# A change to a kernel

A Trainium2 kernel in raw Bass. Each change is traced through the code before it is run; then its result is given, and at the end why.

## The inputs

The reference program's inputs, by name, type and shape:

~~~text
L0_attn_x: float32 [2, 1024, 128]
L0_attn_Wq: float32 [128, 128]
L0_attn_Wk: float32 [128, 128]
L0_attn_Wv: float32 [128, 128]
L0_attn_Wo: float32 [128, 128]
L0_attn_W_down_kv: float32 [128, 32]
L0_attn_W_up_k: float32 [32, 128]
L0_attn_W_up_v: float32 [32, 128]
L0_ffn_router_w: float32 [128, 8]
L0_ffn_w1: float32 [8, 128, 512]
L0_ffn_w2: float32 [8, 512, 128]
L1_attn_attn_norm_w: float32 [128]
L1_attn_Wq: float32 [128, 1024]
L1_attn_Wk: float32 [128, 1024]
L1_attn_Wv: float32 [128, 1024]
L1_attn_Wo: float32 [1024, 128]
L1_attn_attn_out_norm_w: float32 [128]
L1_attn_mlp_norm_w: float32 [128]
L1_attn_Wgate: float32 [128, 512]
L1_attn_Wup: float32 [128, 512]
L1_attn_Wdown: float32 [512, 128]
L1_ffn_router_w: float32 [8, 128]
L1_ffn_wg: float32 [8, 128, 512]
L1_ffn_wu: float32 [8, 128, 512]
L1_ffn_wd: float32 [8, 512, 128]
~~~

## The kernel

This version passes the check below. Parts that the changes do not touch are left out, as marked.

~~~python
from contextlib import ExitStack
import numpy as np
import concourse.bass as bass
from concourse import mybir
ALU = mybir.AluOpType
ACT = mybir.ActivationFunctionType
AX = mybir.AxisListType.X
F32 = mybir.dt.float32
BF16 = mybir.dt.bfloat16
I32 = mybir.dt.int32
P = 128
B, S, D = 2, 1024, 128
T = B * S
NT = T // P
# ... lines 15 to 17 left out
GH = 4
NG = B * H0 // GH
LAT = 32
SCALE0 = 1.0 / (np.sqrt(np.float32(D)) + np.float32(1e-8))
# ... lines 22 to 26 left out
TWO_ONES = float(np.array([0x3F803F80], np.uint32).view(np.float32)[0])
def load_stack(sp, dram, stack, group, half, loaded):
    for a in range(NPART):
        sp.dma_start(stack[a * NPART * HD:(a + 1) * NPART * HD, half, 0, :, :],
                     dram["parts"][0, half, group, a, :, :, :].unsqueeze(0).to_broadcast([NPART, HD, GH, S])
                     ).then_inc(loaded, 16)
    keys = dram["parts"][1, half, group, :, :, :, :].rearrange("k r h t -> (k r) h t")
    sp.dma_start(stack[0:KR, half, 1, :, :], keys.unsqueeze(0).to_broadcast([NPART, NPART * HD, GH, S])).then_inc(loaded, 16)
def host_constants():
    i = np.arange(S, dtype=np.float32)
    p = np.arange(P)
    c = np.float32(-DECAY)
    ramp = np.stack([np.exp(c * i), np.exp(-c * i)]).astype(np.float32)
    u = np.arange(2 * S - P)[None, :] - (S - P) - p[:, None]
    bound = (np.float32(CLAMP) * np.exp(-c * u.astype(np.float32))).astype(np.float32)
    rest = np.where(u > 0, np.exp(2 * c * u.astype(np.float32)), 1.0).astype(np.float32)
    ident = np.eye(P, dtype=np.float32)
    before = (p[:, None] < p[None, :]).astype(np.float32)
# ... lines 45 to 51 stand in the diff
    }
def attention_setup(nc, mem, dram, io):
    with ExitStack() as ctx:
        sb, ps, sem = tools(nc, ctx)
        wq, wk, wv = (sb(n, [P, D]) for n in ("wq", "wk", "wv"))
        wd, wu = sb("wd", [P, LAT]), sb("wu", [LAT, 2, D])
        wkv, wkv_t, l_t = sb("wkv", [P, D]), sb("wkv_t", [P, D]), sb("l_t", [LAT, P])
        w_qk, w_val = sb("w_qk", [P, 2, D]), sb("w_val", [P, D])
# ... lines 60 to 65 left out
        bank = [ps(f"setup{i}", [P, 512]) for i in range(8)]
# ... lines 67 to 76 left out
        block = ctx.enter_context(nc.Block())
# ... lines 78 to 140 left out
        def _(act):
# ... lines 142 to 146 left out
            for c in range(4):
                act.wait_ge(transposed, c + 1)
                act.copy(x_t[:, c * 512:(c + 1) * 512], bank[c][:, :]).then_inc(x_copied, 1)
# ... lines 150 to 154 left out
            def first_part(n):
                act.wait_ge(scaled, 2 * n + 2)
                act.copy(parts[:, n, 0, :], full[:, n % 2, :]).then_inc(part0, 1)
            def second_part(n):
                act.wait_ge(left1, n + 1)
                act.copy(parts[:, n, 1, :], left[:, n % 2, :]).then_inc(part1, 1)
# ... lines 161 to 164 left out
            for t in range(NT):
                if t % 4 == 0:
                    act.wait_ge(valued, t // 4 + 1)
                last = act.copy(
# ... lines 169 to 180 left out
        def _(pool):
            pool.memset(stack0[64:96, :, 1, :, :].bitcast(F32), TWO_ONES).then_inc(rows_set, 1)
        @block.vector
        def _(dve):
            dve.memset(ones[:, :], 1.0).then_inc(ones_in, 1)
            dve.wait_ge(weights_in, 6 * 16)
            dve.tensor_tensor(wkv[:, :], wk[:, :], wv[:, :], ALU.add).then_inc(kv_summed, 1)
# ... lines 188 to 232 left out
            dve.tensor_scalar(mem["clamps"][:, :], limits[:, 0:1], -1.0, 1.0, ALU.mult, ALU.add).then_inc(judged, 1)
def tools(nc, ctx, last=False):
# ... lines 235 to 241 left out
    def sb(name, shape, dt=F32):
        return ctx.enter_context(nc.sbuf_tensor(f"{name}_{stage}", shape, dt))
    def ps(name, shape, dt=F32):
        return ctx.enter_context(nc.psum_tensor(f"{name}_{stage}", shape, dt))
    def sem(name):
        taken.append(ctx.enter_context(nc.semaphore(f"{name}_{stage}")))
        return taken[-1]
# ... lines 249 to 260 left out
def attention_scores(nc, mem, dram):
    with ExitStack() as ctx:
        sb, ps, sem = tools(nc, ctx)
        NU = SB * GH + SB // 2
        HALF = S // 2
# ... lines 266 to 285 left out
        stacks_in = [[sem(f"stacks_in{half}_{i}") for i in range(3)] for half in range(2)]
# ... lines 287 to 292 left out
        weighted, o_copied, o_turned, o_inv, o_done = sem("weighted"), sem("o_copied"), sem("o_turned"), sem("o_inv"), sem("o_done")
        block = ctx.enter_context(nc.Block())
# ... lines 295 to 298 left out
        unit_at = {u: n for n, u in enumerate(units)}
        def first(g):
# ... lines 301 to 310 left out
        for n, (kind, tile, h) in enumerate(units):
# ... lines 312 to 319 left out
        def merge(begin, early):
# ... lines 321 to 323 left out
            for n, step in enumerate(steps):
# ... lines 325 to 332 left out
        orders = {(begin, early): merge(begin, early) for begin in (0, EARLY) for early in (0, EARLY)}
        finish_at = {key: key[0] + sum(kind == "row" for kind, _, _ in order[:order.index(("turn", 0, 0))])
                     for key, order in orders.items()}
        product_order = [(kind, tile) for kind, tile, half in schedule + tail if kind == "late" or (kind == "weigh" and half == 1)]
# ... lines 337 to 347 left out
        def _(sp):
            with sp.If(sp.value_load(mem["clamps"][0:1, 0:1], min_val=0, max_val=1) == 0):
                def load(g):
                    for half in range(2):
                        load_half(g, half)
                def load_half(g, half):
                    load_stack(sp, dram, stack[g.third], g.n, half, stacks_in[half][g.third])
                def store_neg(g):
                    sp.wait_ge(neg_copied, g.n + 1)
                    for half in range(2):
                        sp.dma_start(stack[g.third][KR:KR + NPART, half, 0, :, :].rearrange("k h (t c) -> k (h t) c", c=P),
# ... lines 359 to 379 left out
        def _(pe):
            with pe.If(pe.value_load(mem["clamps"][0:1, 0:1], min_val=0, max_val=1) == 0):
                def row_unit(g, n):
                    tile, h, part = n // (2 * GH), n // 2 % GH, n % 2
                    if n == 0:
                        pe.wait_ge(stacks_in[0][g.third], (g.round + (g.third != 0)) * LOADS * 16)
                        if not first(g):
                            pe.wait_ge(neg_copied, g.n)
                    if not (first(g) and n < 2):
                        pe.wait_ge(row_done, g.n * NA + n - 1)
                    pe.matmul(row[:, n % 2, :], stack[g.third][0:KR, 0, 0, h, tile * P:(tile + 1) * P],
                              stack[g.third][0:KR, 0, 1, h, part * HALF:(part + 1) * HALF],
                              start=True, stop=True).then_inc(row_ready, 1)
                def wide_row_unit(n):
# ... lines 394 to 396 left out
                    for part in range(2):
# ... lines 398 to 405 left out
                def column_unit(g, n):
# ... lines 407 to 413 left out
                    if kind == "tile":
                        at = tile * P
# ... lines 416 to 420 left out
                    else:
                        for c in range(2 * GH):
                            at, hh = (2 * tile + c // GH) * P, c % GH
# ... lines 424 to 426 left out
                def weigh(g, tile, part):
                    if tile == 0 and part == 0:
                        pe.wait_ge(v_staged, g.n + 1)
                        if not first(g):
                            pe.wait_ge(o_done, g.n)
# ... lines 432 to 482 left out
        def _(act):
            with act.If(act.value_load(mem["clamps"][0:1, 0:1], min_val=0, max_val=1) == 0):
                def finish(g):
# ... lines 486 to 488 left out
                    act.copy(o_t[:, :], out_ps[:, :]).then_inc(o_copied, 1)
# ... lines 490 to 509 left out
        def _(pool):
            with pool.If(pool.value_load(mem["clamps"][0:1, 0:1], min_val=0, max_val=1) == 0):
# ... lines 512 to 516 left out
                def body(g, nxt, before, after, begin, early):
# ... lines 518 to 522 left out
                    for n, (kind, tile, h) in enumerate(units):
                        if kind == "tile" and h == GH - 1:
                            at = tile * P
# ... lines 526 to 545 left out
        def _(dve):
            with dve.If(dve.value_load(mem["clamps"][0:1, 0:1], min_val=0, max_val=1) == 0):
                def row_unit(g, n):
                    tile, h, part = n // (2 * GH), n // 2 % GH, n % 2
                    dve.wait_ge(row_ready, g.n * NA + n + 1)
                    at = S - P - tile * P + part * HALF
                    dve.sem_inc(dve_passed, 1)
                    dve.tensor_tensor_reduce(junk[:, n % 2, :], row[:, n % 2, :], rest[:, at:at + HALF], 1.0, LOWEST,
                                             ALU.mult, ALU.max, top[:, 0, h, tile, part:part + 1]).then_inc(row_done, 1)
# ... lines 555 to 581 left out
                def finish(g):
                    dve.wait_ge(o_turned, g.n + 1)
                    out = out_ps[:, :].rearrange("p (t h r) -> p t h r", t=SB, h=GH)
                    if not first(g):
                        dve.wait_ge(o_done, g.n)
                    dve.reciprocal(recip[:, :, :], out[:, :, :, HD]).then_inc(o_inv, 1)
                    dve.wait_ge(o_inv, g.n + 1)
                    dve.tensor_tensor(o_src[:, g.n, :, :].rearrange("p t (h r) -> p t h r", r=HD), out[:, :, :, 0:HD],
                                      recip[:, :, :].unsqueeze(3).to_broadcast([P, SB, GH, HD]), ALU.mult).then_inc(o_done, 1)
# ... lines 591 to 609 left out
def attention_general(nc, mem, dram, io):
    with ExitStack() as ctx:
        sb, ps, sem = tools(nc, ctx)
# ... lines 613 to 618 left out
        loaded, tables, set_up, scored, steps, maxed, exped, turned, t_copied, weighted, done = (
            sem(n) for n in ("loaded", "tables", "set_up", "scored", "steps", "maxed", "exped", "turned", "t_copied",
# ... lines 621 to 623 left out
        block = ctx.enter_context(nc.Block())
# ... lines 625 to 639 left out
        def _(sp):
            with general(sp):
                sp.dma_start(bound[:, :], io["c_bound"]).then_inc(tables, 16)
                sp.wait_ge(tables, 16)
                with sp.Fori(0, NG) as g:
                  with sp.Fori(0, GH) as h:
                    hold(sp, done, g * (GH * SB) + h * SB + 1)
                    for a in range(NPART):
                        sp.dma_start(queries[a * NPART * HD:(a + 1) * NPART * HD, :],
                                     parts[0, 0, g, a, :, h, :].unsqueeze(0).to_broadcast([NPART, HD, S])).then_inc(loaded, 16)
                    sp.dma_start(keys[0:KR, :], parts[1, 0, g, :, :, h, :].rearrange("k r t -> (k r) t")
                                 .unsqueeze(0).to_broadcast([NPART, NPART * HD, S])).then_inc(loaded, 16)
# ... lines 652 to 674 left out
        def _(act):
            def body(g, h, shift, n):
                hold(act, maxed, n + 1)
                act.activation(prob[:, :], clean[:, :], ACT.Exp, bias=neg[:, 0:1], accum_out=denom[:, 0:1]).then_inc(exped, 1)
            with general(act):
                head_tiles(act, body)
        @block.vector
        def _(dve):
            def body(g, h, shift, n):
# ... lines 684 to 689 left out
                def at(table):
                    return table[:, bass.ds(shift * P, S)]
                dve.tensor_copy(clean[:, :], at(low)).then_inc(steps, 1)
# ... lines 693 to 706 left out
            with general(dve):
                dve.wait_ge(tables, 16)
                dve.tensor_scalar(low[:, :], bound[:, :], -1.0, None, ALU.mult).then_inc(set_up, 1)
                dve.wait_ge(set_up, 1)
# ... lines 711 to 723 left out
def attention_output(nc, mem, io):
    with ExitStack() as ctx:
        sb, ps, sem = tools(nc, ctx)
# ... lines 727 to 730 left out
        loaded, turned, copied, projected, added = (sem(n) for n in ("wo_in", "turned", "copied", "projected", "added"))
        stat_steps = sem("stat_steps")
        ident, o_src, x, y = mem["ident"], mem["o_src"], mem["x_tok"], mem["y"]
        block = ctx.enter_context(nc.Block())
        @block.sync
        def _(sp):
            sp.dma_start(wo[:, :], io["L0_attn_Wo"]).then_inc(loaded, 16)
            load_expert_weights(sp, mem, io, 0)
            sp.wait_ge(loaded, 16)
        @block.tensor
        def _(pe):
            pe.wait_ge(loaded, 16)
            for c in range(NT // 4 + 1):
                if c < NT // 4:
                    pe.wait_ge(ordered, c + 1)
                    if c >= 2:
                        pe.wait_ge(copied, c - 1)
                    for k in range(4):
                        last = pe.transpose(turned_ps[c % 2][:, k * P:(k + 1) * P], o_tok[:, 4 * c + k, :], ident[:, :])
                    last.then_inc(turned, 1)
                if c:
                    n = c - 1
                    pe.wait_ge(copied, n + 1)
                    if n >= 2:
                        pe.wait_ge(added, n - 1)
                    for k in range(4):
                        last = pe.matmul(out_ps[n % 2][:, k * P:(k + 1) * P], a_t[:, n % 2, k * P:(k + 1) * P],
                                         wo[:, :], start=True, stop=True)
                    last.then_inc(projected, 1)
        @block.scalar
        def _(act):
            for c in range(NT // 4):
                act.wait_ge(turned, c + 1)
                if c >= 2:
                    act.wait_ge(projected, c - 1)
                act.copy(a_t[:, c % 2, :], turned_ps[c % 2][:, :]).then_inc(copied, 1)
        @block.vector
        def _(dve):
            for c in range(NT // 4):
                b, t = 4 * c // SB, 4 * c % SB
                dve.tensor_copy(o_tok[:, 4 * c:4 * c + 4, :].rearrange("p t (g r) -> p g t r", r=GH * HD),
                                o_src[:, b * (NG // B):(b + 1) * (NG // B), t:t + 4, :]).then_inc(ordered, 1)
            step = Steps(dve, stat_steps)
            for c in range(NT // 4):
                dve.wait_ge(projected, c + 1)
                dve.tensor_tensor(y[:, 4 * c:4 * c + 4, :], x[:, 4 * c:4 * c + 4, :],
                                  out_ps[c % 2][:, :].rearrange("p (t d) -> p t d", d=D), ALU.add).then_inc(added, 1)
                dve.wait_ge(added, c + 1)
                statistics(dve, mem, step, range(4 * c, 4 * c + 4))
def layer_norm(nc, mem, out=None, io=None, weight=None):
    with ExitStack() as ctx:
        sb, ps, sem = tools(nc, ctx)
        mv = mem["mv"]
        var, std, inv = sb("var", [P, NT]), sb("std", [P, NT]), sb("inv", [P, NT])
        bank = [ps(f"norm_ps{i}", [P, 512]) for i in range(4)]
# ... lines 786 to 794 left out
        block = ctx.enter_context(nc.Block())
        @block.vector
        def _(dve):
            step = Steps(dve, steps)
            dve.tensor_scalar(var[:, :], mv[:, :, 1], EPS, None, ALU.add).then_inc(var_in, 1)
            dve.wait_ge(std_in, 1)
            step(dve.reciprocal(inv[:, :], std[:, :]))
            if weight is not None:
                step(dve.tensor_tensor(square[:, :], inv[:, :], inv[:, :], ALU.mult))
                step(dve.tensor_tensor(square[:, :], square[:, :], mv[:, :, 1], ALU.mult))
                dve.tensor_scalar(mean[:, :], square[:, :], EPS, None, ALU.add).then_inc(var_in, 1)
# ... lines 806 to 817 left out
        def _(act):
            act.wait_ge(var_in, 1)
            act.activation(std[:, :], var[:, :], ACT.Sqrt).then_inc(std_in, 1)
            if weight is not None:
                act.wait_ge(var_in, 2)
                act.activation(std2[:, :], mean[:, :], ACT.Sqrt).then_inc(std_in, 1)
            if out is None:
                for c in range(NT // 4):
                    act.wait_ge(turned, c + 1)
                    act.copy(target[:, c * 512:(c + 1) * 512], bank[c][:, :]).then_inc(copied, 1)
        if out is None:
            @block.tensor
            def _(pe):
                for t in range(NT):
                    pe.wait_ge(ready, t + 1)
                    last = pe.transpose(bank[t // 4][:, t % 4 * P:t % 4 * P + P], to_turn[:, t, :], ident[:, :])
                    if t % 4 == 3:
                        last.then_inc(turned, 1)
        if out is not None or weight is not None:
            @block.sync
            def _(sp):
                if weight is not None:
                    sp.dma_start(w_row[:, :], io[weight].rearrange("(a d) -> a d", a=1).to_broadcast([P, D])).then_inc(w_in, 16)
                    sp.wait_ge(w_in, 16)
                    return
                for c in range(4):
                    sp.wait_ge(normed, NT // 4 * (c + 1))
                    sp.dma_start(out.rearrange("b (t p) d -> p (b t) d", p=P)[:, 4 * c:4 * c + 4, :],
                                 x[:, 4 * c:4 * c + 4, :]).then_inc(stored, 16)
                sp.wait_ge(stored, 64)
# ... lines 848 to 852 left out
def route(nc, mem, io, layer):
# ... lines 854 to 857 left out
    with ExitStack() as ctx:
        sb, ps, sem = tools(nc, ctx)
# ... lines 860 to 863 left out
        before, ones = sb("before", [P, P], BF16), sb("ones", [P, P], BF16)
# ... lines 865 to 872 left out
        slot, own, is_kept, at, out_at = (sb(n, [P, NT]) for n in ("slot", "own", "is_kept", "at", "out_at"))
# ... lines 874 to 886 left out
        loaded, zeroed, set_up, routed, steps, exp_in, exped = (
# ... lines 888 to 893 left out
        block = ctx.enter_context(nc.Block())
        @block.sync
        def _(sp):
            sp.dma_start(before_f[:, :], io["c_before"]).then_inc(loaded, 16)
            sp.dma_start(order[:, :], io["c_order"]).then_inc(loaded, 16)
            sp.dma_start(number[:, :], io["c_number"]).then_inc(loaded, 16)
            sp.dma_start(token[:, :], io["c_token"]).then_inc(loaded, 16)
            if layer == 0:
                sp.dma_start(router[:, :], io["L0_ffn_router_w"]).then_inc(loaded, 16)
            else:
                sp.dma_start(router_e[:, :], io["L1_ffn_router_w"]).then_inc(loaded, 16)
            sp.wait_ge(set_up, 2)
            for r in range(0, rows, 4 * P):
                sp.dma_start(table[r:r + 4 * P, :].rearrange("(p k) d -> p k d", k=4), empty[:, :, :]).then_inc(zeroed, 16)
            for r in range(0, K * T, 4 * P):
                sp.dma_start(mem[f"results{layer}"][r:r + 4 * P, :].rearrange("(p k) d -> p k d", k=4),
                             empty[:, :, 0:D]).then_inc(cleared, 16)
            sp.wait_ge(zeroed, 16 * (rows // (4 * P)))
            sp.wait_ge(cleared, 16 * (K * T // (4 * P)))
        @block.tensor
        def _(pe):
            pe.wait_ge(loaded, 80)
# ... lines 916 to 934 left out
        def _(act):
            act.wait_ge(exp_in, 1)
            act.activation(e_x[:, :, :], left[:, :, :], ACT.Exp).then_inc(exped, 1)
            for k in range(K):
                act.copy(rows_x[k][:, :, 0:D], x[:, :, :]).then_inc(numbered, 1)
        def wide(a):
            return a.unsqueeze(2).to_broadcast([P, NT, E])
        def tiles(a):
            return a.unsqueeze(1).to_broadcast([P, NT, E])
        @block.vector
        def _(dve):
            step = Steps(dve, steps)
            dve.wait_ge(loaded, 80)
# ... lines 948 to 950 left out
            dve.memset(empty[:, :, 0:D], 0.0).then_inc(set_up, 1)
            dve.memset(empty[:, :, D:RW].bitcast(I32), 4 * T).then_inc(set_up, 1)
# ... lines 953 to 958 left out
            step(dve.tensor_reduce(denom[:, :], e_x[:, :, :], AX, ALU.add), dve.tensor_reduce(mx[:, :], e_x[:, :, :], AX, ALU.max))
# ... lines 960 to 967 left out
            if layer == 1:
                step(dve.scalar_tensor_tensor(left[:, :, :], pick[0][:, :, :], -2.0, e_x[:, :, :], ALU.mult, ALU.add))
# ... lines 970 to 972 left out
                step(dve.tensor_tensor(denom[:, :], prob1[:, :], prob2[:, :], ALU.add))
                step(dve.tensor_scalar(denom[:, :], denom[:, :], 1e-6, None, ALU.add))
# ... lines 975 to 977 left out
                step(dve.tensor_tensor(prod[:, :, :], pick[0][:, :, :], wide(prob1[:, :]), ALU.mult),
                     dve.tensor_tensor(left[:, :, :], pick[1][:, :, :], wide(prob2[:, :]), ALU.mult),
                     dve.tensor_tensor(same[:, :, :], pick[0][:, :, :], pick[1][:, :, :], ALU.add))
                step(dve.tensor_tensor(weight[:, :, :], prod[:, :, :], left[:, :, :], ALU.add))
                step(dve.scalar_tensor_tensor(weight[:, :, :], same[:, :, :], -1.0, weight[:, :, :], ALU.add, ALU.add))
                step(dve.memset(found[:, :], 0))
                for n in range(BITS // 2):
# ... lines 985 to 987 left out
                    step(dve.tensor_tensor(
                        reach[:, :, :, :], weight[:, :, :].unsqueeze(1).to_broadcast([P, 3, NT, E]),
                        cand[:, :, :].bitcast(F32).unsqueeze(2).to_broadcast([P, 3, NT, E]), ALU.is_ge))
                    with nc.allow_low_precision(reason="counts up to NT are exact"):
                        dve.tensor_reduce(counts[:, :, :], reach[:, :, :, :].rearrange("p c t e -> p c e t"),
                                          AX, ALU.add).then_inc(count_in, 1)
# ... lines 994 to 996 left out
                    with nc.allow_low_precision(reason="up to three times a power of two is exact"):
                        step(dve.tensor_reduce(added[:, :], holds[:, :, :].rearrange("p c e -> p e c"), AX, ALU.add))
# ... lines 999 to 1002 left out
                with nc.allow_low_precision(reason="counts up to NT are exact"):
                    dve.tensor_reduce(count[:, :], above[:, :, :].rearrange("p t e -> p e t"), AX, ALU.add).then_inc(count_in, 1)
                dve.wait_ge(count_out, BITS // 2 + 1)
                step(dve.tensor_scalar(room[:, :], count_ps[:, 0, :], -1.0, float(cap), ALU.mult, ALU.add))
            else:
                step(dve.tensor_copy(picked_b[:, :, :], pick[0][:, :, :]))
            def earlier(n):
# ... lines 1010 to 1013 left out
                while d < NT:
                    step(dve.tensor_tensor(b[:, d:NT, :], a[:, d:NT, :], a[:, 0:NT - d, :], ALU.add),
                         dve.tensor_copy(b[:, 0:d, :], a[:, 0:d, :]))
                    a, b, d = b, a, 2 * d
                step(dve.tensor_tensor(place[:, :, :], a[:, :, :], place_ps[:, :, :], ALU.add))
            earlier(0)
            if layer == 1:
                step(dve.tensor_tensor(fit[:, :, :], place[:, :, :], tiles(room[:, :]), ALU.is_lt))
                step(dve.tensor_tensor(fit[:, :, :], fit[:, :, :], picked_b[:, :, :], ALU.mult))
                step(dve.tensor_tensor(kept[:, :, :], fit[:, :, :], above[:, :, :], ALU.add))
                step(dve.tensor_copy(picked_b[:, :, :], kept[:, :, :]))
                earlier(1)
            for k in range(K):
                step(dve.tensor_tensor(prod[:, :, :], pick[k][:, :, :], place[:, :, :], ALU.mult))
                step(dve.tensor_reduce(slot[:, :], prod[:, :, :], AX, ALU.add))
                step(dve.tensor_tensor(prod[:, :, :], pick[k][:, :, :], tiles(number[:, :]), ALU.mult))
                step(dve.tensor_reduce(own[:, :], prod[:, :, :], AX, ALU.add))
                if layer == 0:
                    step(dve.tensor_scalar(is_kept[:, :], slot[:, :], float(cap), None, ALU.is_lt))
                else:
                    step(dve.tensor_tensor(prod[:, :, :], pick[k][:, :, :], kept[:, :, :], ALU.mult))
                    step(dve.tensor_reduce(is_kept[:, :], prod[:, :, :], AX, ALU.add))
                step(dve.tensor_scalar(slot[:, :], slot[:, :], float(cap - 1), None, ALU.min))
                step(dve.scalar_tensor_tensor(at[:, :], own[:, :], float(cap), slot[:, :], ALU.mult, ALU.add))
                step(dve.tensor_scalar(out_at[:, :], is_kept[:, :], -far, far, ALU.mult, ALU.add))
                step(dve.tensor_tensor(out_at[:, :], out_at[:, :], at[:, :], ALU.add))
                step(dve.tensor_copy(out_index[k][:, :], out_at[:, :]),
                     dve.tensor_scalar(rows_x[k][:, :, D].bitcast(I32), token[:, :], k * T, None, ALU.add),
# ... lines 1042 to 1044 left out
        def _(pool):
            pool.wait_ge(zeroed, 16 * (rows // (4 * P)))
            for k in range(K):
                pool.wait_ge(index_in, k + 1)
                pool.wait_ge(numbered, k + 1)
                for t in range(NT):
                    pool.indirect_dma_start(table[:, :], bass.IndirectOffsetOnAxis(out_index[k][:, t:t + 1], 0),
                                            rows_x[k][:, t, :], None, bounds_check=rows - 1, oob_is_err=False).then_inc(sent, 16)
            pool.wait_ge(sent, 16 * NT * K)
# ... lines 1054 to 1056 left out
def load_expert_weights(sp, mem, io, layer):
    names = expert_names(layer)
    up, down, loaded = mem["up_w"], mem["down_w"], mem[f"weights_in{layer}"]
    for j, name in enumerate(names[:-1]):
        sp.dma_start(up[:, j, :, :], io[f"L{layer}_ffn_{name}"].rearrange("e d f -> d e f")).then_inc(loaded, 16)
    sp.dma_start(down[:, :, :], io[f"L{layer}_ffn_{names[-1]}"].rearrange("e (c p) d -> p (e c) d", p=P)).then_inc(loaded, 16)
def experts(nc, mem, io, layer):
# ... lines 1064 to 1069 left out
    def pieces(e):
        at = e * cap
        while at < (e + 1) * cap:
            end = min((at // P + 1) * P, (e + 1) * cap)
            yield at // P, at % P, at % P + end - at
            at = end
    with ExitStack() as ctx:
        sb, ps, sem = tools(nc, ctx)
# ... lines 1078 to 1090 left out
        block = ctx.enter_context(nc.Block())
        @block.sync
        def _(sp):
            for c in range(chunks):
                sp.dma_start(rows_in[:, 4 * c:4 * c + 4, :],
                             table[4 * c * P:(4 * c + 4) * P, :].rearrange("(k p) d -> p k d", p=P)).then_inc(r_in[c], 16)
            if layer == 0:
                load_linear_weights(sp, mem, io)
            for c in range(chunks):
                sp.wait_ge(r_in[c], 16)
        @block.gpsimd
        def _(pool):
            for t in range(tiles):
                pool.wait_ge(out_in, ((t + 1) * P - 1) // cap + 1)
                pool.wait_ge(r_in[t // 4], 16)
                pool.indirect_dma_start(results[:, :], bass.IndirectOffsetOnAxis(rows_in[:, t, D:RW].bitcast(I32), 0),
                                        rows_out[:, t, :], None, bounds_check=K * T - 1, oob_is_err=False
                                        ).then_inc(mem[f"returned{layer}"], 16)
            pool.wait_ge(mem[f"returned{layer}"], 16 * tiles)
        @block.tensor
        def _(pe):
# ... lines 1112 to 1128 left out
            def down(e, k):
                found = list(pieces(e))
                if k < len(found):
                    tile, a, b = found[k]
                    at = tile * P + a - e * cap
# ... lines 1134 to 1137 left out
                    for c in range(FC):
                        last = pe.matmul(down_ps[e % 2][a:b, k, :], hidden[e % 2][:, c, at:at + b - a],
# ... lines 1140 to 1155 left out
        def _(act):
            for n in range(E * FC):
                e, c = n // FC, n % FC
                act.wait_ge(upped, n + 1)
                if layer == 0:
                    if c == 0 and e >= 2:
                        act.wait_ge(downed, e - 1)
                    act.activation(hidden[e % 2][:, c, :], up_ps[n % 2][0][:, 0:cap], ACT.Gelu_apprx_tanh).then_inc(h_in, 1)
                else:
                    if n >= 2:
                        act.wait_ge(h_in, n - 1)
                    act.activation(acted[:, n % 2, :], up_ps[n % 2][0][:, 0:cap], ACT.Silu).then_inc(acted_in, 1)
        @block.vector
        def _(dve):
# ... lines 1170 to 1180 left out
            def results_out(e):
                dve.wait_ge(downed, e + 1)
                for k, (tile, a, b) in enumerate(pieces(e)):
# ... lines 1184 to 1194 left out
def combine(nc, mem, io, layer):
    K = 1 + layer
    with ExitStack() as ctx:
        sb, ps, sem = tools(nc, ctx)
        got = [sb(f"got{k}", [P, NT, D]) for k in range(K)]
        loaded = [sem(f"got_in{c}") for c in range(NT // 4)]
# ... lines 1201 to 1203 left out
        block = ctx.enter_context(nc.Block())
        @block.sync
        def _(sp):
            for c in range(NT // 4):
                for k in range(K):
                    rows = mem[f"results{layer}"][k * T + 4 * c * P:k * T + (4 * c + 4) * P, :]
                    sp.dma_start(got[k][:, 4 * c:4 * c + 4, :], rows.rearrange("(t p) d -> p t d", p=P)).then_inc(loaded[c], 16)
        @block.vector
        def _(dve):
            if folding:
                scale_output_weights(dve, mem, folding)
            step = Steps(dve, stat_steps)
            for c in range(NT // 4):
                dve.wait_ge(loaded[c], K * 16)
                for k in range(K):
                    for t in range(4 * c, 4 * c + 4):
                        last = dve.scalar_tensor_tensor(y[:, t, :], got[k][:, t, :], gate[:, k, t:t + 1],
                                                        (x, y)[k][:, t, :], ALU.mult, ALU.add)
                    last.then_inc(summed, 1)
                    dve.wait_ge(summed, K * c + k + 1)
                statistics(dve, mem, step, range(4 * c, 4 * c + 4))
        if folding:
            @block.tensor
            def _(pe):
                fold_weights_products(pe, mem, folding)
            @block.scalar
            def _(act):
# ... lines 1231 to 1236 stand in the diff
        w_row = sb("w_row", [P, D])
        square, mean, std, inv = (sb(n, [P, NT]) for n in ("square", "mean", "std", "inv"))
        bank = [ps(f"rms_ps{i}", [P, 512]) for i in range(4)]
        loaded, steps, var_in, std_in, normed, turned, copied = (
            sem(n) for n in ("rms_loaded", "rms_steps", "rms_var", "rms_std", "rms_normed", "rms_turned", "rms_copied"))
        y, h_tok, h_t, ident, mv = mem["y"], mem["h_tok"], mem["h_t"], mem["ident"], mem["mv"]
        block = ctx.enter_context(nc.Block())
        @block.sync
        def _(sp):
            sp.dma_start(w_row[:, :], io[weight].rearrange("(a d) -> a d", a=1).to_broadcast([P, D])).then_inc(loaded, 16)
            sp.wait_ge(loaded, 16)
        @block.vector
        def _(dve):
            step = Steps(dve, steps)
            step(dve.tensor_tensor(square[:, :], mv[:, :, 0], mv[:, :, 0], ALU.mult))
            step(dve.tensor_scalar(square[:, :], square[:, :], EPS, None, ALU.add))
            dve.tensor_tensor(mean[:, :], square[:, :], mv[:, :, 1], ALU.add).then_inc(var_in, 1)
            dve.wait_ge(std_in, 1)
            step(dve.reciprocal(inv[:, :], std[:, :]))
            dve.wait_ge(loaded, 16)
            for t in range(NT):
                dve.scalar_tensor_tensor(h_tok[:, t, :], y[:, t, :], inv[:, t:t + 1], w_row[:, :],
                                         ALU.mult, ALU.mult).then_inc(normed, 1)
        @block.scalar
        def _(act):
            act.wait_ge(var_in, 1)
            act.activation(std[:, :], mean[:, :], ACT.Sqrt).then_inc(std_in, 1)
            for c in range(NT // 4):
                act.wait_ge(turned, c + 1)
                act.copy(h_t[:, c * 512:(c + 1) * 512], bank[c][:, :]).then_inc(copied, 1)
        @block.tensor
        def _(pe):
            for t in range(NT):
                pe.wait_ge(normed, t + 1)
                last = pe.transpose(bank[t // 4][:, t % 4 * P:t % 4 * P + P], h_tok[:, t, :], ident[:, :])
                if t % 4 == 3:
                    last.then_inc(turned, 1)
def load_linear_weights(sp, mem, io):
    loaded = mem["linear_in"]
    for n in "qkv":
        sp.dma_start(mem[f"w_{n}"][:, :, :], io["L1_attn_W" + n].rearrange("d (h e) -> d h e", h=H1)).then_inc(loaded, 16)
    sp.dma_start(mem["w_o"][:, :, :], io["L1_attn_Wo"].rearrange("(h e) d -> e h d", h=H1)).then_inc(loaded, 16)
    sp.dma_start(mem["norm_w"][:, :], io["L1_attn_attn_out_norm_w"].rearrange("(d a) -> d a", a=1)).then_inc(loaded, 16)
# ... lines 1280 to 1289 left out
def fold_weights_products(pe, mem, fold):
    turn_ps, fold_ps, turned_w = fold["turn_ps"], fold["fold_ps"], fold["turned_w"]
    pe.wait_ge(mem["linear_in"], 80)
    for h in range(H1 + 1):
        if h < H1:
            if h >= 2:
                pe.wait_ge(fold["t_copied"], h - 1)
            for k, n in enumerate("qkv"):
# ... lines 1298 to 1308 left out
def fold_weights_copies(act, mem, fold):
    a_w, vm_w = mem["a_w"], mem["vm_w"]
    for h in range(H1 + 1):
        if h < H1:
            act.wait_ge(fold["turned"], h + 1)
            if h >= 2:
                act.wait_ge(fold["folded"], h - 1)
            act.copy(fold["turned_w"][:, h % 2, :, :], fold["turn_ps"][h % 2][:, :, :]).then_inc(fold["t_copied"], 1)
        if h:
            g = h - 1
            act.wait_ge(fold["folded"], g + 1)
            act.copy(a_w[:, g, :], fold["fold_ps"][g % 2][:, 0, :])
            act.copy(vm_w[:, g, 0:D], mem["w_v"][:, g, :])
            act.copy(vm_w[:, g, D:2 * D], fold["fold_ps"][g % 2][:, 1, :]).then_inc(fold["f_copied"], 1)
# ... lines 1323 to 1342 stand in the diff
            sem(n) for n in ("la_o", "squared", "la_steps", "root_in", "root_out", "la_scaled", "y_in"))
        x, y, h_t, h_tok, a_w, vm_w = (mem[n] for n in ("x_tok", "y", "h_t", "h_tok", "a_w", "vm_w"))
        block = ctx.enter_context(nc.Block())
        HH = H1 // 2
        STEPS = 6
        def summed_at(n):
            return n * STEPS + 1
        @block.sync
        def _(sp):
            sp.dma_start(causal[:, :], io["c_causal"]).then_inc(loaded, 16)
            sp.dma_start(mem["w_gate"][:, :], io["L1_attn_Wgate"]).then_inc(mem["mlp_in"], 16)
            sp.dma_start(mem["w_up"][:, :], io["L1_attn_Wup"]).then_inc(mem["mlp_in"], 16)
# ... lines 1355 to 1368 stand in the diff
                for h in range(H1):
                    if h % HH == 0 and n:
                        pe.wait_ge(m_copied, 2 * (n - 1) + h // HH + 1)
                    last = pe.matmul(work[h // HH][:, h % HH, :], a_w[:, h, :], h_t[:, n * P:(n + 1) * P], start=True, stop=True)
# ... lines 1373 to 1405 stand in the diff
                    last = pe.matmul(outs[h // 2][:, h % 2, :], mixed[:, h, :], vm_w[:, h, :], start=True, stop=True)
                if half == 1:
                    last.then_inc(o_done, 1)
            for n in range(NT):
                queries(n)
                if n:
                    project(n - 1, 0)
                attend(n)
                if n:
                    project(n - 1, 1)
                gather(n)
                mix(n)
            project(NT - 1, 0)
            project(NT - 1, 1)
        @block.scalar
        def _(act):
            def root(n):
                act.wait_ge(root_in, n + 1)
                act.activation(std[:, n % 2, :], mean[:, n % 2, :], ACT.Sqrt).then_inc(root_out, 1)
            for n in range(NT):
# ... lines 1426 to 1432 stand in the diff
                    if n > 1:
                        act.wait_ge(steps, summed_at(n - 2))
                    for k in range(4):
                        last = act.activation(squares[:, 2 * k:2 * k + 2, :], outs[k][:, :, 0:D], ACT.Square)
                    last.then_inc(squared, 1)
                for half in range(2):
# ... lines 1439 to 1445 stand in the diff
            act.wait_ge(steps, summed_at(NT - 2))
            for k in range(4):
                last = act.activation(squares[:, 2 * k:2 * k + 2, :], outs[k][:, :, 0:D], ACT.Square)
            last.then_inc(squared, 1)
            root(NT - 1)
        @block.vector
        def _(dve):
# ... lines 1453 to 1473 stand in the diff
                dve.tensor_scalar(mean[:, n % 2, :], mean[:, n % 2, :], 1.0 / P, EPS, ALU.mult, ALU.add).then_inc(root_in, 1)
                dve.wait_ge(root_out, n + 1)
                step(dve.reciprocal(inv[:, n % 2, :], std[:, n % 2, :]))
                for k in range(4):
                    last = dve.tensor_tensor(heads[:, 2 * k:2 * k + 2, :], outs[k][:, :, D:2 * D],
                                             inv[:, n % 2, 2 * k:2 * k + 2].unsqueeze(2).to_broadcast([P, 2, D]), ALU.mult)
                last.then_inc(scaled, 1)
                dve.wait_ge(scaled, n + 1)
                step(dve.tensor_reduce(total[:, :], heads[:, :, :].rearrange("p h d -> p d h"), AX, ALU.add))
                step(dve.tensor_tensor(y[:, n, :], total[:, :], x[:, n, :], ALU.add))
                statistics(dve, mem, step, [n])
            for n in range(NT):
                mask(n)
                add_up(n)
# ... lines 1488 to 1490 left out
def gated_mlp(nc, mem, io):
    FC = F0 // P
    with ExitStack() as ctx:
        sb, ps, sem = tools(nc, ctx)
# ... lines 1495 to 1500 left out
        x, y, h_t = mem["x_tok"], mem["y"], mem["h_t"]
        around = sem("m_around")
        block = ctx.enter_context(nc.Block())
        NB = T // 512
        @block.tensor
        def _(pe):
# ... lines 1507 to 1516 left out
            for b in range(NB):
                for c in range(FC):
# ... lines 1519 to 1521 left out
                    for j, w in enumerate((w_gate, w_up)):
                        last = pe.matmul(up_ps[n % 2][j][:, :], w[:, c * P:(c + 1) * P], h_t[:, b * 512:(b + 1) * 512],
# ... lines 1524 to 1529 left out
        def _(act):
            for n in range(NB * FC):
                act.wait_ge(upped, n + 1)
                if n >= 2:
                    act.wait_ge(h_in, n - 1)
                act.activation(acted[:, n % 2, :], up_ps[n % 2][0][:, :], ACT.Silu).then_inc(acted_in, 1)
        @block.vector
        def _(dve):
            step = Steps(dve, stat_steps)
            dve.tensor_tensor(y[:, :, :], y[:, :, :], x[:, :, :], ALU.add).then_inc(around, 1)
            dve.wait_ge(around, 1)
            for b in range(NB + 1):
                if b < NB:
                    for c in range(FC):
                        n = b * FC + c
                        dve.wait_ge(acted_in, n + 1)
                        if b >= 2:
                            dve.wait_ge(downed, b - 1)
                        dve.tensor_tensor(hidden[:, b % 2, c, :], acted[:, n % 2, :], up_ps[n % 2][1][:, :], ALU.mult).then_inc(h_in, 1)
                if b:
                    dve.wait_ge(downed, b)
                    dve.tensor_tensor(y[:, 4 * b - 4:4 * b, :], y[:, 4 * b - 4:4 * b, :], down_ps[(b - 1) % 2][:, :, :], ALU.add).then_inc(added, 1)
                    dve.wait_ge(added, b)
                    statistics(dve, mem, step, range(4 * b - 4, 4 * b))
def two_layers(nc, io, out):
    with ExitStack() as ctx:
        sb, ps, sem = tools(nc, ctx, last=True)
# ... lines 1557 to 1572 left out
        mem.update(stats=sb("stats", [P, NT, 6]), mv=sb("mv", [P, NT, 2]))
        with ExitStack() as layer:
            sb, ps, sem = tools(nc, layer)
            mem.update(v_src=sb("v_src", [P, NG, SB, 32]), o_src=sb("o_src", [P, NG, SB, 32]), rest=sb("rest", [P, 2 * S - P]))
            with ExitStack() as scores:
                sb0, _, _ = tools(nc, scores)
# ... lines 1579 to 1583 left out
            mem.update({f"w_{n}": sb(f"w_{n}", [P, H1, P]) for n in "qkvo"}, norm_w=sb("norm_w", [P, 1]))
# ... lines 1585 to 1588 left out
            mem.update(a_w=sb("a_w", [P, H1, D]), vm_w=sb("vm_w", [P, H1, 2 * D]))
            combine(nc, mem, io, 0)
            mem.update(h_tok=sb("h_tok", [P, NT, D]), h_t=sb("h_t", [P, T]))
# ... lines 1592 to 1603 left out
def kernel(**inputs):
# ... lines 1605 to 1614 left out
    out = nc.dram_tensor("out_0_dram", (B, S, D), _mybir.dt.float32, kind="ExternalOutput").ap()
# ... lines 1616 to 1618 left out
~~~

## The check

Each version is built for the chip and then run in the instruction-level simulator with its race detector on. The run must end, and the outputs must be finite and agree with the reference within bounds. A version can fail by a data race, a semaphore race, a deadlock, NaN or inf, wrong values, a read of memory that it has not written, or a refusal by the build. The simulator fills memory that was never written with NaN and refuses most reads of bytes that still belong to an earlier tile.

## Change 1, to the kernel above

~~~diff
--- before.py
+++ after.py
@@ -45,7 +45,7 @@
     return {
         "c_ramp": np.ascontiguousarray(np.broadcast_to(ramp[None], (P, 2, S))),
         "c_bound": bound, "c_rest": rest, "c_ident": ident, "c_before": before,
-        "c_causal": (p[:, None] <= p[None, :]).astype(np.float32),
+        "c_causal": (p[:, None] % HC <= np.arange(HC)[None, :]).astype(np.float32),
         "c_order": np.ascontiguousarray(np.broadcast_to(np.arange(E, 0, -1, dtype=np.float32), (P, E))),
         "c_token": (np.arange(NT, dtype=np.int32)[None, :] * P + p[:, None].astype(np.int32)),
         "c_number": np.ascontiguousarray(np.broadcast_to(np.arange(E, dtype=np.float32), (P, E))),
@@ -1231,6 +1231,7 @@
                 fold_weights_copies(act, mem, folding)
 H1 = 8
 NC1 = S // P
+HC = P // 2
 def rms_norm(nc, mem, io, weight):
     with ExitStack() as ctx:
         sb, ps, sem = tools(nc, ctx)
@@ -1323,20 +1324,19 @@
 def linear_attention(nc, mem, io):
     with ExitStack() as ctx:
         sb, ps, sem = tools(nc, ctx)
-        chunk_t = [sb(f"chunk_t{i}", [P, P]) for i in range(2)]
-        chunk_k = [sb(f"chunk_k{i}", [P, D]) for i in range(2)]
         sums = [sb(f"sums{i}", [P, D]) for i in range(2)]
+        sums_half = sb("sums_half", [P, D])
         query = sb("query", [P, H1, P])
-        scores = sb("scores", [P, H1, P])
+        scores = sb("scores", [P, H1, HC])
         mixed = sb("mixed", [P, H1, P])
-        causal = sb("causal", [P, P])
+        causal = sb("causal", [P, HC])
         squares = sb("squares", [P, H1, D])
         mean, std, inv = sb("o_mean", [P, 2, H1]), sb("o_std", [P, 2, H1]), sb("o_inv", [P, 2, H1])
         heads = sb("heads", [P, H1, D])
         total = sb("heads_sum", [P, D])
         work = [ps(f"work{i}", [P, 4, P]) for i in range(4)]
         outs = [ps(f"outs{i}", [P, 2, 2 * D]) for i in range(4)]
-        loaded, set_up, staged = sem("la_loaded"), sem("la_set"), sem("staged")
+        loaded = sem("la_loaded")
         q_done, q_copied, s_done, s_copied = sem("q_done"), sem("q_copied"), sem("s_done"), sem("s_copied")
         m_done, m_copied, g_done, g_copied = sem("m_done"), sem("m_copied"), sem("g_done"), sem("g_copied")
         o_done, squared, steps, root_in, root_out, scaled, y_in = (
@@ -1355,14 +1355,6 @@
             sp.dma_start(mem["w_down"][:, :, :], io["L1_attn_Wdown"].rearrange("(c p) d -> p c d", p=P)).then_inc(mem["mlp_in"], 16)
             load_expert_weights(sp, mem, io, 1)
             sp.wait_ge(loaded, 16)
-        @block.gpsimd
-        def _(pool):
-            for n in range(NT):
-                c = n % 2
-                if n >= 2:
-                    pool.wait_ge(o_done, n - 1)
-                pool.tensor_copy(chunk_t[c][:, :], h_t[:, n * P:(n + 1) * P]).then_inc(staged, 1)
-                pool.tensor_copy(chunk_k[c][:, :], h_tok[:, n, :]).then_inc(staged, 1)
         @block.tensor
         def _(pe):
             def queries(n):
@@ -1373,33 +1365,34 @@
                     if h % HH == HH - 1:
                         last.then_inc(q_done, 1)
             def attend(n):
-                c = n % 2
-                pe.wait_ge(staged, 2 * n + 2)
-                for half in range(2):
-                    pe.wait_ge(q_copied, 2 * n + half + 1)
-                    if n:
-                        pe.wait_ge(g_copied, n)
-                    pe.matmul(work[2 + half][:, :, :], chunk_t[c][:, :], query[:, half * HH:(half + 1) * HH, :],
-                              start=True, stop=True).then_inc(s_done, 1)
+                pe.wait_ge(q_copied, 2 * n + 2)
+                for part in range(2):
+                    at = n * P + part * HC
+                    last = pe.matmul(work[2][part * HC:(part + 1) * HC, :, :].rearrange("p a (b q) -> p (a b) q", q=HC),
+                                     h_t[:, at:at + HC], query[:, :, part * HC:(part + 1) * HC], start=True, stop=True)
+                last.then_inc(s_done, 1)
+            def gather(n):
+                if n:
+                    pe.wait_ge(g_copied, 2 * n)
+                pe.matmul(work[3][:, 0, :], h_tok[0:HC, n, :], h_tok[0:HC, n, :], start=True, stop=True)
+                pe.matmul(work[3][:, 1, :], h_tok[:, n, :], h_tok[:, n, :], start=True, stop=True).then_inc(g_done, 1)
             def mix(n):
-                c = n % 2
-                for half in range(2):
-                    pe.wait_ge(s_copied, 2 * n + half + 1)
-                    first = n % NC1 == 0
-                    last = pe.matmul(work[half][:, :, :], chunk_k[c][:, :], scores[:, half * HH:(half + 1) * HH, :],
-                                     start=True, stop=first)
-                    if not first:
-                        pe.wait_ge(g_copied, n)
-                        last = pe.matmul(work[half][:, :, :], sums[(n - 1) % 2][:, :], query[:, half * HH:(half + 1) * HH, :],
-                                         start=False, stop=True)
-                    last.then_inc(m_done, 1)
-            def gather(n):
-                pe.wait_ge(s_copied, 2 * n + 1)
-                pe.matmul(work[2][:, 0, :], chunk_k[n % 2][:, :], chunk_k[n % 2][:, :], start=True, stop=True).then_inc(g_done, 1)
+                pe.wait_ge(s_copied, n + 1)
+                first = n % NC1 == 0
+                into = [work[part][:, :, :].rearrange("p a (b q) -> p (a b) q", q=HC) for part in range(2)]
+                for part in range(2):
+                    last = pe.matmul(into[part], h_tok[part * HC:(part + 1) * HC, n, :],
+                                     scores[part * HC:(part + 1) * HC, :, :], start=True, stop=(first and part == 0))
+                    if first and part == 0:
+                        last.then_inc(m_done, 1)
+                if not first:
+                    pe.matmul(into[0], sums[(n - 1) % 2][:, :], query[:, :, 0:HC], start=False, stop=True).then_inc(m_done, 1)
+                pe.wait_ge(g_copied, 2 * n + 1)
+                pe.matmul(into[1], sums_half[:, :], query[:, :, HC:P], start=False, stop=True).then_inc(m_done, 1)
             def project(n, half):
                 for h in range(half * HH, (half + 1) * HH):
                     if h % HH == 0:
-                        pe.wait_ge(m_copied, 2 * n + h // HH + 1)
+                        pe.wait_ge(m_copied, 2 * n + 2)
                         if n and half == 0:
                             pe.wait_ge(scaled, n)
                             pe.wait_ge(squared, n)
@@ -1426,7 +1419,7 @@
                 for half in range(2):
                     act.wait_ge(q_done, 2 * n + half + 1)
                     if n:
-                        act.wait_ge(m_done, 2 * (n - 1) + half + 1)
+                        act.wait_ge(m_done, 2 * n)
                     act.copy(query[:, half * HH:(half + 1) * HH, :], work[half][:, :, :]).then_inc(q_copied, 1)
                 if n:
                     act.wait_ge(o_done, n)
@@ -1439,7 +1432,8 @@
                     act.wait_ge(m_done, 2 * n + half + 1)
                     if n:
                         act.wait_ge(o_done, n)
-                    act.copy(mixed[:, half * HH:(half + 1) * HH, :], work[half][:, :, :]).then_inc(m_copied, 1)
+                    act.copy(mixed[:, :, half * HC:(half + 1) * HC],
+                             work[half][:, :, :].rearrange("p a (b q) -> p (a b) q", q=HC)).then_inc(m_copied, 1)
                     if n and half == 0:
                         root(n - 1)
             act.wait_ge(o_done, NT)
@@ -1453,21 +1447,21 @@
             step = Steps(dve, steps)
             dve.wait_ge(loaded, 16)
             def mask(n):
-                for half in range(2):
-                    dve.wait_ge(s_done, 2 * n + half + 1)
-                    if n:
-                        dve.wait_ge(m_done, 2 * (n - 1) + half + 1)
-                    dve.tensor_tensor(scores[:, half * HH:(half + 1) * HH, :], work[2 + half][:, :, :],
-                                      causal[:, :].unsqueeze(1).to_broadcast([P, HH, P]), ALU.mult).then_inc(s_copied, 1)
-            def add_up(n):
-                dve.wait_ge(g_done, n + 1)
+                dve.wait_ge(s_done, n + 1)
                 if n:
                     dve.wait_ge(m_done, 2 * n)
-                if n % NC1 == 0:
-                    dve.tensor_copy(sums[n % 2][:, :], work[2][:, 0, :]).then_inc(g_copied, 1)
-                else:
-                    dve.wait_ge(g_copied, n)
-                    dve.tensor_tensor(sums[n % 2][:, :], sums[(n - 1) % 2][:, :], work[2][:, 0, :], ALU.add).then_inc(g_copied, 1)
+                dve.tensor_tensor(scores[:, :, :], work[2][:, :, :].rearrange("p a (b q) -> p (a b) q", q=HC),
+                                  causal[:, :].unsqueeze(1).to_broadcast([P, H1, HC]), ALU.mult).then_inc(s_copied, 1)
+            def add_up(n):
+                if n:
+                    dve.wait_ge(m_done, 2 * n)
+                    dve.wait_ge(g_copied, 2 * n)
+                dve.wait_ge(g_done, n + 1)
+                for part, into in enumerate((sums_half, sums[n % 2])):
+                    if n % NC1 == 0:
+                        dve.tensor_copy(into[:, :], work[3][:, part, :]).then_inc(g_copied, 1)
+                    else:
+                        dve.tensor_tensor(into[:, :], sums[(n - 1) % 2][:, :], work[3][:, part, :], ALU.add).then_inc(g_copied, 1)
             def finish(n):
                 dve.wait_ge(squared, n + 1)
                 step(dve.tensor_reduce(mean[:, n % 2, :], squares[:, :, :], AX, ALU.add))
~~~

### Trace

1. Hunks in order.
   - `c_causal` becomes [128, 64], keyed on `p % HC`. `HC = P // 2` = 64 is added after `NC1`.
   - `chunk_t`, `chunk_k`, `set_up` and `staged` go. `sums_half` [128, 128] comes. `scores` and `causal` shrink to a last size of 64.
   - The gpsimd block goes.
   - `attend` writes `work[2]` as two partition halves with one `s_done`. `gather` writes `work[3]` columns 0:128 and 128:256. `mix` splits by query half over `work[0]` and `work[1]`. `project` waits for `m_copied` 2n+2.
   - On the scalar engine, the query copy waits for `m_done` 2n, and `mixed` is filled by query halves.
   - On the vector engine, `mask` is one instruction and `add_up` makes two `g_copied` increments.

2. Constants. `HC` is read inside `host_constants`, whose body runs at call time. The call itself is in a left-out part. `p[:, None] % HC <= np.arange(HC)[None, :]` gives [128, 64] because `%` binds tighter than `<=`. Row 70 is 6, so it keeps queries 6..63. The DMA `causal[:, :]` from `io["c_causal"]` therefore has matching shapes, provided the unseen declaration takes its shape from the array.

3. Removed copies. Is `h_tok` or `h_t` complete before the tensor engine reads it directly? Both come from `layer_norm`, an earlier block. The removed gpsimd block read them with no wait of its own, so the block boundary already carried that order. In the printed lines nothing here writes either one. Every wait on `staged` (`pe.wait_ge(staged, 2 * n + 2)`) and every use of `chunk_*` is gone with the block.

4. `attend` operands. The stationary operand `h_t[:, at:at+64]` is [128, 64], so 64 output partitions. The moving operand `query[:, :, part*64:...]` is [128, 8, 64] = 512 columns. The output `work[2][64:128]`, viewed as (a b) q, has a step 128 and b step 64 with count 2, which merges into step 64, count 8: one contiguous 2 KiB bank. The output starts at 0 and 64, legal column tiles. The Trainium skill's PSUM page lets different column tiles share a bank on disjoint partitions. `start=True` on part 1 clears only bits, and only in its own quadrants.

5. `attend` order. Can attend(n) overwrite `work[2]` while mask(n-1) reads it? The old `g_copied` wait is gone. mix(n-1), earlier on the same queue, executed `pe.wait_ge(s_copied, n + 1)` with n-1, that is `s_copied` >= n, which is mask(n-1) complete. For n=1 the value is 1, and `mask` increments once per trip. `query` is complete at `q_copied` 2n+2, both half copies. The order holds.

6. `gather`. The first matmul contracts partitions 0:64 of `h_tok[0:HC, n, :]` into [128, 128], and the second contracts all 128. They target disjoint columns of `work[3]`. Could different row tiles collide in that bank? The second needs rows 0..63 as well, which the first is using, so the two are not disjoint row tiles able to stream side by side. The TensorE page says matmuls start and finish in program order. No group accumulates there, so the second `start=True` loses nothing. `g_done` sits on the second, which covers the first. Reuse: gather(n) waits for `g_copied` 2n, exactly the two reads of add_up(n-1); at n=1 that is 2, at n=15 it is 30.

7. `mix` by trip.
   - n=0: `first` is true. Part 0 has start and stop, incrementing `m_done` to 1. Part 1 starts `work[1]` from rows 64:128 (both operands begin at partition 64). After `g_copied` >= 1, `sums_half` accumulates and `m_done` reaches 2.
   - n=5: part 0 opens `work[0]`, part 1 opens `work[1]`, then `sums[0]` times the first-half queries closes `work[0]` (`m_done` 11). After `g_copied` >= 11, `sums_half` closes `work[1]` (12).
   - n=8 repeats the n=0 shape with 17 and 18; n=15 gives 31 and 32.
   
   The two open groups occupy different banks, so neither start clears the other's bits. The concurrent row tiles 0:64 and 64:128 also write different banks.

8. Is `sums[(n-1) % 2]` finished when mix(n) reads it? Its writer makes `g_copied` reach 2n. `mix` itself waits for 2n+1 only afterwards, but gather(n), just before on the tensor queue, has `pe.wait_ge(g_copied, 2 * n)`. `work[0]` and `work[1]` still held queries; attend's `q_copied` 2n+2 shows that both were copied out before mix overwrites them.

9. Arithmetic. The second query half needs the earlier chunks, the first 64 keys of this chunk, and its own causal part. `sums_half` = `sums[n-1]` + columns 0:128 of `work[3]`, which is the first two; the masked scores give the third. The first half gets `sums[n-1]` and its own mask. At n=0 and n=8 both targets are plain copies, so the batch resets. The head index (a b) = 2a+b runs 0..7 in scores, outputs and `mixed` alike.

10. `add_up` hazards. `sums_half` was read by mix(n-1), and `sums[n % 2]` = `sums[(n-2) % 2]` also by mix(n-1). `m_done` 2n covers both. The read of `sums[(n-1) % 2]` is the same-engine case that the VectorE page warns goes stale without a semaphore; `dve.wait_ge(g_copied, 2 * n)` closes it. The part 1 instruction does not read what part 0 wrote. One operand in PSUM and one in SBUF are legal.

11. `mask`. It reads `work[2]` after `s_done` n+1, on the second matmul, so all 128 partitions are written. Rewriting `scores` waits for `m_done` 2n. The broadcast [128, 8, 64] matches.

12. Scalar side. The query copy at n waits for `m_done` 2n, which is both readers of both query halves; attend(n-1) precedes them in order. The `mixed` half 0 copy reads `work[0]` after 2n+1 while the tensor engine may write `work[1]`, another bank. queries(n+1) refills `work[h // HH]` only after `m_copied` 2n+1 and 2n+2. `project` reads all 128 columns of each head, hence 2n+2. Before new copies, `act.wait_ge(o_done, n)` protects `mixed`.

13. Cycles. On trip n the tensor engine runs queries, project half 0, attend, project half 1, gather, mix. mix needs s_copied (mask) and `g_copied` 2n+1 (add_up). Those need `s_done`, `m_done` 2n and `g_done`, all issued earlier. add_up follows mask in `mask(n)`, `add_up(n)`. Is finish(n-1) a blocker? Its calls are left out, but it needs `squared` n, from `o_done` n, which project(n-1, 1) issues before gather(n). The root for it follows the half 0 copy at `m_done` 2n+1, which does not wait for finish(n-1): project(n-1, 0) asks only for `scaled` n-1. No circle appears.

14. Semaphores and space. Each of `g_copied`, `m_done` and `s_copied` has one incrementing engine, and each count was matched above. SBUF falls, since four [128, 128] buffers and half of `scores` leave for one [128, 128] buffer. PSUM stays at eight banks.

15. Weighing. No fault was found on the printed lines. The riskiest new access is mix(n)'s read of `sums[(n-1) % 2]`, which has no wait of its own; gather's `pe.wait_ge(g_copied, 2 * n)` closes it. Residual doubt lies in the half-array fp32 matmuls and the unseen constant declaration. The forecast is a pass.

Verdict before the run: it passes the check (chance of passing: 88 in 100).

### Result

The version passed the check. It also gave the right result on a Trainium2 chip.

## Why change 1 passed

A near version failed with a data race:

~~~text
PsumBankConflict: PSUM bank conflict (core 0): DVE READ(work3_7419) and the earlier PE WRITE(work3_7419) both use PSUM bank 3, partitions 0-31, and nothing orders them: the earlier instruction is PE instruction #2602 and engine DVE is only synchronized with PE instructions through #2601.
Prior Instruction I-7445 :  PE Matmult out=[dt.float32@work3_7419_set+128:[[512, 128], [1, 128]]] in=[dt.float32@h_tok_50_set:[[2048, 128], [1, 128]], dt.float32@h_tok_50_set:[[2048, 128], [1, 128]]] start_tensor_calc=True stop_tensor_calc=True tile_size=(128, 128) tile_position=(0, 0)  update:S[g_done_7419]++1
[cut]
~~~

From that version to this one:

~~~diff
--- before.py
+++ after.py
@@ -1375,5 +1375,5 @@
                 if n:
                     pe.wait_ge(g_copied, 2 * n)
-                pe.matmul(work[3][:, 0, :], h_tok[0:HC, n, :], h_tok[0:HC, n, :], start=True, stop=True).then_inc(g_done, 1)
+                pe.matmul(work[3][:, 0, :], h_tok[0:HC, n, :], h_tok[0:HC, n, :], start=True, stop=True)
                 pe.matmul(work[3][:, 1, :], h_tok[:, n, :], h_tok[:, n, :], start=True, stop=True).then_inc(g_done, 1)
             def mix(n):
@@ -1457,6 +1457,6 @@
                     dve.wait_ge(m_done, 2 * n)
                     dve.wait_ge(g_copied, 2 * n)
+                dve.wait_ge(g_done, n + 1)
                 for part, into in enumerate((sums_half, sums[n % 2])):
-                    dve.wait_ge(g_done, 2 * n + part + 1)
                     if n % NC1 == 0:
                         dve.tensor_copy(into[:, :], work[3][:, part, :]).then_inc(g_copied, 1)
~~~

The likeliest break was bank `work[3]`, which `gather` writes with two matmuls, columns 0:128 and then 128:256, and `add_up` reads with two Vector instructions. The Trainium skill's PSUM page states that a TensorE write and a VectorE read of one bank and quadrant collide even at disjoint columns, so every read must follow the second matmul.

Here only the second matmul carries `.then_inc(g_done, 1)`, and `dve.wait_ge(g_done, n + 1)` stands before both reads. Matmuls complete in program order, so the one count covers both. In the other direction, `pe.wait_ge(g_copied, 2 * n)` holds gather(n) until both reads of the previous trip are done.

The near version incremented `g_done` on each matmul and waited for `2 * n + part + 1` inside the loop. For part 0 that is met by the first matmul alone. The message shows this: the earlier write is PE #2602, to `work3_7419_set+128`, the second matmul, while DVE is synchronized only through #2601. The read is thus that of part 0. Its columns are other ones than those being written, but the bank is the same.

The trace in hindsight. Step 6 decided it: "`g_done` sits on the second, which covers the first." It closed the order without naming the danger, that a part 0 read would share the bank with the second matmul; step 15 ranked the `sums` read as riskier.

Step 13 is false in "asks only for `scaled` n-1": project(n-1, 0) also waits for `m_copied` 2n and, when n-1 is not 0, `squared` n-1. No circle follows. Step 13 also rested on left-out `finish` calls, step 2 on an unseen declaration, and step 3 on block order whose calls are left out. The pass and the correct chip result settle step 15's doubts about half-array matmuls and the constant declaration.

To carry over. When two matmuls with no wait between them fill different columns of one PSUM bank and quadrant, and another engine reads the bank piece by piece, check that the first read waits for the last of these matmuls, not just for the one that wrote its columns.
